# A change to a kernel

A Trainium2 kernel in raw Bass. Each change is traced through the code before it is run; then its result is given, and at the end why.

## The inputs

From the reference program:

~~~python
kernel_name = 'mk_audio_tower_d1_tok_audfeat1024_r4_dab1db'
~~~

The reference program's inputs, by name, type and shape:

~~~text
x: float32 [16, 128, 750]
L0_tok_W: float32 [256, 128]
L0_tok_b: float32 [256]
L0_attn_Wd: float32 [2, 256, 64]
L0_attn_bd: float32 [2, 64]
L0_attn_Wi: float32 [2, 256, 64]
L0_attn_bi: float32 [2, 64]
L0_attn_A_log: float32 [2, 64]
L0_attn_Wo: float32 [2, 64, 256]
L0_attn_bo: float32 [2, 256]
L0_attn_Ws: float32 [2, 64, 256]
L0_attn_bs: float32 [2, 256]
L0_attn_gamma: float32 [256]
L0_attn_beta: float32 [256]
L0_ffn_router_w: float32 [16, 256]
L0_ffn_correction_bias: float32 [16]
L0_ffn_gate_w: float32 [16, 256, 64]
L0_ffn_up_w: float32 [16, 256, 64]
L0_ffn_down_w: float32 [16, 64, 256]
L0_ffn_shared_gate_w: float32 [512, 256]
L0_ffn_shared_up_w: float32 [512, 256]
L0_ffn_shared_down_w: float32 [256, 512]
~~~

## The kernel

This version passes the check below. Parts that the changes do not touch are left out, as marked.

~~~python
from contextlib import ExitStack
import concourse.bass as bass
from concourse import mybir
F32 = mybir.dt.float32
F32R = mybir.dt.float32r
ALU = mybir.AluOpType
ACT = mybir.ActivationFunctionType
AX = mybir.AxisListType
CHAIN = {
    0.0: [(0, "y", (1, 0))],
    0.5: [(0, "y", (1, 1))],
    1.0: [(0, "ln2_stats", 1)],
    1.5: [(1, "ewma", 0)],
    2.0: [(0, "ln2_norm", 1)],
    2.5: [(1, "ewma", 1)],
    3.0: [(0, "x2t", (1, 0))],
    3.5: [(0, "x2t", (1, 1)), (1, "tok", 0)],
    4.0: [(0, "logit", 1), (1, "tok", 1)],
    4.5: [(0, "logit_t", 1), (1, "ln1_stats", 0)],
    5.0: [(1, "tok", 2)],
    5.5: [(1, "tok", 3), (0, "route_scores", 1)],
    6.5: [(1, "spread", 0), (0, "route_groups", 1)],
    7.0: [(0, "y", (2, 0))],
    7.5: [(0, "y", (2, 1)), (1, "ln1_stats", 1)],
    8.0: [(0, "route_pick", 1), (1, "spread", 1)],
    9.0: [(1, "pre", (0, 0)), (0, "route_weights", 1)],
    9.5: [(1, "tok", 4)],
    10.0: [(1, "tok", 5), (1, "ln1_stats", 2)],
    10.5: [(0, "comb_store", 1)],
    11.0: [(1, "spread", 2)],
    12.0: [(1, "pre", (0, 1))],
    12.5: [(0, "ln2_stats", 2)],
    13.5: [(0, "ln2_norm", 2)],
    14.0: [(1, "pre", (0, 2))],
    14.5: [(0, "x2t", (2, 0))],
    15.0: [(0, "x2t", (2, 1)), (1, "ssm_log", 0)],
    15.5: [(0, "logit", 2)],
    16.5: [(0, "logit_t", 2)],
    17.0: [(1, "ssm_decay", 0)],
    17.5: [(0, "route_scores", 2)],
    18.0: [(1, "ssm_scan", 0)],
    18.5: [(1, "split", (0, 0))],
    19.0: [(0, "route_groups", 2), (1, "split", (0, 1))],
    20.0: [(1, "carry", 0), (0, "route_pick", 2)],
    20.5: [(1, "pre", (1, 0))],
    21.0: [(1, "pre", (1, 1)), (0, "route_weights", 2)],
    21.5: [(1, "pre", (1, 2))],
    22.0: [(1, "ssm_log", 1)],
    22.5: [(0, "comb_store", 2)],
    23.5: [(1, "ssm_decay", 1)],
    24.5: [(1, "ssm_scan", 1)],
    25.0: [(1, "split", (1, 0))],
    25.5: [(1, "class_row", 0), (1, "residual", 0), (1, "split", (1, 1))],
    26.0: [(1, "residual", 1)],
    26.5: [(1, "y", (0, 0)), (1, "residual", 2)],
    27.0: [(1, "y", (0, 1)), (1, "residual", 3)],
    27.5: [(1, "ln2_stats", 0)],
    28.0: [(1, "residual", 4)],
    28.5: [(1, "ln2_norm", 0), (1, "residual", 5)],
    29.5: [(1, "x2t", (0, 0))],
    30.0: [(1, "x2t", (0, 1))],
    30.5: [(1, "logit", 0)],
    31.0: [(1, "logit_t", 0)],
    32.0: [(1, "route_scores", 0)],
    33.0: [(1, "route_groups", 0)],
    34.0: [(1, "route_pick", 0)],
    35.0: [(1, "route_weights", 0)],
    35.5: [(1, "comb_store", 0)],
}
PREPARE = {
    0.0: [("tokw", 0)],
    3.5: [("tokw", 1)],
    4.0: [("tokw", 2)],
    11.0: [("routed", 0)],
    12.0: [("softplus", 0)],
    13.5: [("routed", 1)],
    14.5: [("fold", 1)],
    14.6: [("fold", 2)],
    15.5: [("fold", 3), ("fold", 4), ("routed", 2), ("shared", 0)],
    16.5: [("shared", 1)],
    17.5: [("shared", 2), ("routed", 3)],
    20.2: [("shared", 3)],
    21.7: [("routed", 4)],
    22.5: [("shared", 4)],
    23.0: [("shared", 5)],
    24.0: [("routed", 5)],
    26.5: [("staged", 0)],
}
DEFERRED = {
    0.0: [("logit", 0)],
    0.5: [("logit_t", 0)],
    1.0: [("route_scores", 0)],
    1.5: [("route_groups", 0)],
    2.0: [("route_pick", 0)],
    2.5: [("route_weights", 0), ("comb_store", 0)],
}
def audio_tower_kernel(nc, x, tok_w, tok_b, wd, bd, wi, bi, a_log, wo, bo, ws, bs, router_w, corr_bias,
                       gate_w, up_w, down_w, sh_gate_w, sh_up_w, sh_down_w, out):
    B, C, T = x.shape
    D = tok_w.shape[0]
    N = wd.shape[2]
    E, _, H = gate_w.shape
    HS = sh_gate_w.shape[0]
    P = 128
    NP = B // 2
    TT = 500
    NT = 2 * T // TT
    TP = 125
    SUB = TT // TP
    NJ = NT * SUB
    KD = D // P
    MS = HS // P
    MR = E * H // P
    M = MS + MR
    NG, EG = 4, E // 4
    SLOTS = NT * M
    ALPHA = 0.1
    EPS = 1e-5
    BIG = 3e38
    RING = 4
    LAG = 2
    W_IN, W_FOLD = 6 + 1, 4 + 2 + 4 + 4 + 1
    assert C == P and D == 2 * P and 2 * N == P and 2 * H == P and 2 * T == NT * TT and M == 12
    with ExitStack() as ctx:
        def sb(name, shape, dt=F32):
            return ctx.enter_context(nc.sbuf_tensor(name, shape, dt))
        def ps(name, shape):
            return ctx.enter_context(nc.psum_tensor(name, shape, F32))
        def sem(name):
            return ctx.enter_context(nc.semaphore(name))
        gate_hi, gate_lo = (sb(f"gate_{s}", [P, KD, M * P], F32R) for s in ("hi", "lo"))
        up_hi, up_lo = (sb(f"up_{s}", [P, KD, M * P], F32R) for s in ("hi", "lo"))
        down_hi, down_lo = (sb(f"down_{s}", [P, M, D], F32R) for s in ("hi", "lo"))
        stage = sb("stage", [P, 2 * NJ * D])
        h_tok = stage[0:TP, 0:NJ * D].rearrange("p (j d) -> p j d", d=D)
        h2 = stage[0:TP, NJ * D:2 * NJ * D].rearrange("p (j d) -> p j d", d=D)
        x_in = sb("x_in", [P, 2, T])
        ew = sb("ew", [P, 2, T])
        ends10 = sb("ends10", [P, 2, 2])
        xn2 = sb("xn2", [TP, SUB, D])
        rb = sb("rb", [P, 2, TT])
        x_hi = sb("x_hi", [P, NT, KD, TT], F32R)
        x_lo = sb("x_lo", [P, NT, KD, TT], F32R)
        zt = sb("zt", [P, T])
        ut = sb("ut", [P, T])
        t1 = sb("t1", [P, T])
        t2 = sb("t2", [P, T])
        states = sb("states", [P, 2, T], F32R)
        blocks = sb("blocks", [P, 4, TT])
        sg, hid = blocks[:, 0:2, :], blocks[:, 2:4, :]
        hid_hi = sb("hid_hi", [P, 3, TT], F32R)
        hid_lo = sb("hid_lo", [P, 3, TT], F32R)
        cb = sb("cb", [P, RING, TT])
        rstd_dram = nc.dram_tensor("rstd_scratch", (NT, TT), F32, kind="Internal").ap()
        comb_dram = nc.dram_tensor("comb_scratch", (NT, E, TT), F32, kind="Internal").ap()
        ident = sb("ident", [P, P])
        tokwT = sb("tokwT", [P, D])
        f0 = sb("f0", [P, P])
        cb0 = sb("cb0", [P, 1])
        g_hi = sb("g_hi", [P, P], F32R)
        g_lo = sb("g_lo", [P, P], F32R)
        sbd = sb("sbd", [P, 2, P])
# ... lines 163 to 168 left out
        LO = 2 * E
# ... lines 170 to 181 left out
        rstd = [sb(f"rstd{n}", [TP, SUB]) for n in (1, 2)]
        logT = sb("logT", [P, TT])
        sc = sb("sc", [TP, SUB * E])
        sbias = sb("sbias", [TP, SUB * E])
# ... lines 186 to 206 left out
        wo_raw = t2[:, 0:D]
        spare_a = blocks[:, :, :].rearrange("p a n -> p (a n)")[:, MS * D:]
        spare_b = cb[:, :, :].rearrange("p a n -> p (a n)")[:, MS * D:]
        wos = spare_a[:, 0:2 * D].rearrange("p (o d) -> p o d", o=2)
        wdi1 = spare_a[:, 2 * D:3 * D].rearrange("p (k n) -> p k n", k=KD)
# ... lines 212 to 216 left out
        CH = E * H
        chunk = [stage[:, (NJ * D) + n * CH:(NJ * D) + (n + 1) * CH] for n in range(NT)]
        routed_parts = []
        for hi_t, lo_t in ((gate_hi, gate_lo), (up_hi, up_lo)):
            routed_parts += [(hi_t[:, k, HS:], lo_t[:, k, HS:]) for k in range(KD)]
        for m0 in (MS, MS + MR // 2):
            routed_parts.append(tuple(w[:, m0:m0 + MR // 2, :].rearrange("p m d -> p (m d)")
                                      for w in (down_hi, down_lo)))
        sh_a = blocks[:, :, :].rearrange("p a n -> p (a n)")[:, 0:MS * D]
        sh_b = cb[:, :, :].rearrange("p a n -> p (a n)")[:, 0:MS * D]
        sh_raw = [sh_a, sh_b, sh_a]
        g_ps = ps("g_ps", [P, 2, 512])
        u_ps = ps("u_ps", [P, 2, 512])
        ch_ps = ps("ch_ps", [P, 2, 512])
        d_ps = ps("d_ps", [P, SUB, D])
        fold_ps = [g_ps[:, 0, :], g_ps[:, 1, :], u_ps[:, 0, :], u_ps[:, 1, :],
                   d_ps[:, 0:2, :].rearrange("p j d -> p (j d)")]
        shared_ps = fold_ps + [d_ps[:, 2:4, :].rearrange("p j d -> p (j d)")]
        S = {name: sem(name) for name in (
            "x_in0", "x_in1", "zeroed", "zeroed_rw", "ones_done", "w_tok", "w_pre", "w_in", "w_fold", "w_routed0", "w_routed1", "w_routed2", "w_shared0",
            "w_shared1", "ident_done", "const_done", "fold_mm", "fold_ev", "wo_hi_done", "g_hi_done", "rw_hi_done", "spa", "spa_dve",
            "routed_hi", "routed_lo", "shared_mm", "shared_hi", "shared_lo",
            "ends_done", "scan_done", "ew_done", "tok_mm", "tok_ev", "st1", "aggr1", "rstd1", "rstd_st", "rb0", "rb1",
            "pre_mm", "z_ev", "u_ev", "abs_done", "relu_done", "exp_done", "ln_done",
            "delta_done", "decay_done", "drive_done", "ssm_done", "st_hi", "st_lo", "carry_mm", "carry_ev",
            "row_mm", "row_ev", "res_done", "y_mm", "y_ev", "st2", "aggr2", "rstd2", "xn2", "x2t_mm",
            "xhi_done", "xlo_done", "logit_mm", "logit_ev", "logt_mm", "logit_half", "logit_sum", "score_exp", "route", "comb_tr",
            "comb_st", "cb0", "cb1", "cb2", "cb3", "gate_mm", "up_mm", "down_mm", "silu_done", "t_done",
            "hid_done", "hi_done", "lo_done", "fin_done", "out0", "out1", "out2")}
        OUT = [S["out0"], S["out1"], S["out2"]]
        def nth(pair, per_pair, n):
            return pair * per_pair + n
        def wait(eng, name, value):
            if not (isinstance(value, int) and value <= 0):
                eng.wait_ge(S[name], value)
        def inc(ins, name):
            return ins.then_inc(S[name], 1)
        ZU = [1, 3, 4]
        ROUTE = {"scores": 0, "groups": 10, "pick": 18, "weights": 26}
        NROUTE = 30
        NAGGR = 7
        def reads_of(step, arg, pair):
            if step == "tok":
                return [("tok_ev", nth(pair, 6, arg + 1))]
            if step == "pre":
                v = nth(pair, 8, 4 * arg[0] + ZU[arg[1]])
                return [("z_ev", v), ("u_ev", v)]
            if step == "carry":
                return [("carry_ev", nth(pair, 1, 1))]
            if step == "class_row":
                return [("row_ev", nth(pair, 1, 1))]
            if step == "y":
                return [("y_ev", nth(pair, 6, 2 * arg[0] + arg[1] + 1))]
            if step == "x2t":
                return [("xlo_done", nth(pair, 6, 2 * arg[0] + arg[1] + 1))]
            if step == "logit":
                return [("logit_ev", nth(pair, 3, arg + 1))]
            if step == "logit_t":
                return [("logit_sum", nth(pair, 3, arg + 1))]
            return None
        PE_STEPS = ("tok", "pre", "carry", "class_row", "y", "x2t", "logit", "logit_t")
        in_order = [(which, step, arg) for at in sorted(CHAIN) for which, step, arg in CHAIN[at] if step in PE_STEPS]
        bank_of = {(step, arg): n % 2 for n, (_, step, arg) in enumerate(in_order)}
        last_in = [None, None]
        def ch(step, arg):
            return ch_ps[:, bank_of[step, arg], :]
        def banks_at_loop(pair):
            for which, step, arg in in_order:
                last_in[bank_of[step, arg]] = (step, arg, pair + which - 1)
        deferred = [s for at in DEFERRED for s in DEFERRED[at]]
        def chain_at(at, pair, have_next, have_this=True):
            if isinstance(pair, int) and pair == 0:
                for step, arg in DEFERRED.get(at, ()):
                    yield step, arg, 0
            for which, step, arg in CHAIN.get(at, ()):
                if not have_this and (step, arg) in deferred:
                    continue
                if which == 1 and have_next:
                    yield step, arg, pair + 1
                if which == 0 and have_this:
                    yield step, arg, pair
        def shared_part(n):
            if n < 2 * KD:
                pair_ = ((gate_hi, gate_lo), (up_hi, up_lo))[n // KD]
                return [w[:, n % KD, 0:HS].rearrange("p (m c) -> p m c", m=MS) for w in pair_]
            return [w[:, 0:MS, (n % KD) * P:(n % KD + 1) * P] for w in (down_hi, down_lo)]
        def shared_view(n):
            return shared_ps[n].rearrange("p (m c) -> p m c", m=MS)
        def pieces(s):
            got = []
            for b in range(2):
                lo, hi = max(s * TT, b * T), min((s + 1) * TT, (b + 1) * T)
                if lo < hi:
                    got.append((b, lo - b * T, hi - lo, lo - s * TT))
            return got
        def cols(j):
            return j // (NJ // 2), (j % (NJ // 2)) * TP
# ... lines 314 to 317 left out
        def _(sp):
            sp.dma_start(wraw, tok_w.rearrange("(k p) c -> p k c", p=P)).then_inc(S["w_tok"], 16)
            for b in range(2):
                sp.dma_start(x_in[:, b, :], x_v[0][:, b, :]).then_inc(S[f"x_in{b}"], 16)
            for o, a in enumerate((wd, wi)):
                sp.dma_start(wdi0[:, :, o * N:(o + 1) * N],
                             a[0].rearrange("(k p) n -> p k n", p=P)).then_inc(S["w_pre"], 16)
            for half in range(2):
                sp.dma_start(wo_raw[half * N:(half + 1) * N, :], wo[1]).then_inc(S["w_fold"], 16)
            for o, (a, b) in enumerate(((wo, ws), (ws, wo))):
                sp.dma_start(wos[0:N, o, :], a[0]).then_inc(S["w_fold"], 16)
                sp.dma_start(wos[N:P, o, :], b[0]).then_inc(S["w_fold"], 16)
            for o, a in enumerate((wd, wi)):
                sp.dma_start(wdi1[:, :, o * N:(o + 1) * N],
                             a[1].rearrange("(k p) n -> p k n", p=P)).then_inc(S["w_fold"], 16)
            sp.wait_ge(S["zeroed"], 1)
            for b in range(2):
                sp.dma_start(ws1[b * N:(b + 1) * N, b, :], ws[1]).then_inc(S["w_fold"], 16)
            def routed_chunk(n):
                sm = S[f"w_routed{n % NT}"]
                if n >= NT:
                    sp.wait_ge(S["routed_lo"], n - NT + 1)
                if n < 2 * KD:
                    src, k = (gate_w, up_w)[n // KD], n % KD
                    sp.dma_start(chunk[n % NT].rearrange("p (e h) -> p e h", e=E),
                                 src[:, k * P:(k + 1) * P, :].rearrange("e p h -> p e h")).then_inc(sm, 16)
                else:
                    m0 = (n - 2 * KD) * MR // 2
                    rows_ = down_w.rearrange("e h d -> (e h) d").rearrange("(m p) d -> p m d", p=P)
                    sp.dma_start(chunk[n % NT].rearrange("p (m d) -> p m d", d=D),
                                 rows_[:, m0:m0 + MR // 2, :]).then_inc(sm, 16)
            for n in range(NT):
                routed_chunk(n)
            for n, w in enumerate((sh_gate_w, sh_up_w)):
                sp.dma_start(sh_raw[n].rearrange("p (m c) -> p m c", m=MS),
                             w.rearrange("(m p) c -> p m c", p=P)).then_inc(S[f"w_shared{n}"], 16)
            def prepare(what, n):
                if what == "routed" and 1 <= n < NT:
                    routed_chunk(n - 1 + NT)
                    if n == NT - 1:
                        routed_chunk(n + NT)
                elif what == "shared" and n == KD:
                    sp.wait_ge(S["shared_mm"], KD)
                    sp.dma_start(sh_raw[2].rearrange("p (k n) -> p k n", k=KD),
                                 sh_down_w.rearrange("(k p) n -> p k n", p=P)).then_inc(S["w_shared0"], 16)
            def load_x(pair):
                wait(sp, "ew_done", nth(pair - 1, 2, 2))
                for b in range(2):
                    sp.dma_start(x_in[:, b, :], x_v[pair][:, b, :]).then_inc(S[f"x_in{b}"], 16)
            def store(pair, t):
                wait(sp, "fin_done", nth(pair, 2 * NT, 2 * t + 2))
                sp.dma_start(out_v[pair, t], h2[:, t * SUB:(t + 1) * SUB, :]).then_inc(OUT[t], 16)
            def spread(s, pair):
                wait(sp, "rstd1", nth(pair, NT, s + 1))
                sp.dma_start(rstd_dram[s].rearrange("(j p) -> p j", p=TP), rstd[0][:],
                             allow_slow_non_contiguous=True).then_inc(S["rstd_st"], 16)
                wait(sp, "rstd_st", nth(pair, 16 * NT, 16 * (s + 1)))
                sp.dma_start(rb[:, s % 2, :], rstd_dram[s].partition_broadcast(P)).then_inc(S[f"rb{s % 2}"], 16)
            def store_comb(t, pair):
                wait(sp, "comb_tr", nth(pair, NT, t + 1))
                for q in range(4):
                    n = min(32, TP - 32 * q)
                    sp.dma_start(comb_dram[t].rearrange("e (j p) -> e j p", p=TP)[:, :, 32 * q:32 * q + n],
                                 wT[32 * q:32 * q + E, :, 0:n]).then_inc(S["comb_st"], 16)
            def chain(step, arg, pair):
                if step == "comb_store":
                    store_comb(arg, pair)
                elif step == "spread":
                    spread(arg, pair)
            def load_comb(pair, t, m):
                if m == 0:
                    wait(sp, "comb_st", nth(pair, 64 * NT, 64 * (t + 1)))
                else:
                    wait(sp, "t_done", nth(pair, NT * MR, t * MR + m - RING + 1))
                for a in range(2):
                    sp.dma_start(cb[a * H:(a + 1) * H, m % RING, :],
                                 comb_dram[t, 2 * m + a].partition_broadcast(H)).then_inc(S[f"cb{m % RING}"], 16)
            def iteration(pair, have_next, first=False):
                if have_next:
                    load_x(pair + 1)
                for idx in range(SLOTS):
                    t, m = divmod(idx, M)
                    if first and idx == RING:
                        for ahead in range(RING):
                            load_comb(pair, t, ahead)
                    if m < MR and not (first and idx < RING):
                        load_comb(pair, t, m)
                    if m == 2 and idx > M:
                        store(pair, t - 1)
                    elif m == 2 and not first:
                        store(pair - 1, NT - 1)
                    for half in (0.0, 0.5):
                        for step, arg, of in chain_at(idx + half, pair, have_next):
                            chain(step, arg, of)
            for at in sorted({*CHAIN, *PREPARE}):
                for what, n in PREPARE.get(at, ()):
                    prepare(what, n)
                for step, arg, of in chain_at(at, -1, True, have_this=False):
                    chain(step, arg, of)
            iteration(0, True, first=True)
# ... lines 418 to 424 left out
        def _(pool):
# ... lines 426 to 429 left out
            def prepare(what, n):
                if what == "routed":
                    hi_p, lo_p = routed_parts[n]
                    pool.wait_ge(S["routed_hi"], n + 1)
                    inc(pool.tensor_tensor(lo_p, chunk[n % NT], hi_p.bitcast(F32), ALU.subtract), "routed_lo")
            def chain(step, arg, pair):
                if step == "ewma":
                    wait(pool, "scan_done", nth(pair, 4, 2 * arg + 2))
                    inc(pool.tensor_tensor(ew[:, arg, :], ew[:, arg, :], x_in[:, arg, :], ALU.add), "ew_done")
                elif step in ("ln1_stats", "ln2_stats"):
                    n = int(step[2]) - 1
                    wait(pool, f"aggr{n + 1}", nth(pair, NT * NAGGR, NAGGR * (arg + 1)))
                    if n == 0:
                        wait(pool, "rstd_st", nth(pair, 16 * NT, 16 * arg))
                    else:
                        wait(pool, "xn2", nth(pair, 3, arg))
# ... lines 446 to 451 left out
            def ffn(pair, idx):
                wait(pool, "hi_done", nth(pair, SLOTS, idx + 1))
                wait(pool, "down_mm", nth(pair, SLOTS, idx - 2))
                inc(pool.tensor_tensor(hid_lo[:, idx % 3, :], hid[:, idx % 2, :],
                                       hid_hi[:, idx % 3, :].bitcast(F32), ALU.subtract), "lo_done")
            def iteration(pair, have_next):
                for idx in range(SLOTS):
                    for half in (0.0, 0.5):
                        for step, arg, of in chain_at(idx + half, pair, have_next):
                            chain(step, arg, of)
                    ffn(pair, idx)
# ... lines 463 to 474 left out
        def _(act):
            act.dma_start(tokb_bc[:], tok_b.partition_broadcast(TP)).then_inc(S["w_tok"], 16)
            act.dma_start(tokb_col[:, :].unsqueeze(2), tok_b.rearrange("(k p a) -> p k a", p=P, a=1),
                          allow_slow_non_contiguous=True).then_inc(S["w_pre"], 16)
            for half in (vecs[0:N, :], vecs[N:P, :]):
                for n, a in enumerate((bd, bi, a_log)):
                    act.dma_start(half[:, 2 * n:2 * n + 2], a.rearrange("l n -> n l"),
                                  allow_slow_non_contiguous=True).then_inc(S["w_in"], 16)
            act.dma_start(corr_bc[:], corr_bias.partition_broadcast(TP)).then_inc(S["w_in"], 16)
            for n, (a, dst) in enumerate(((bo, brow[:]), (bs, rows[:, 0, :]))):
                act.dma_start(bcol[:, :, n:n + 1], a[0].rearrange("(k p a) -> p k a", p=P, a=1),
                              allow_slow_non_contiguous=True).then_inc(S["w_fold"], 16)
                act.dma_start(dst, a[1].partition_broadcast(TP)).then_inc(S["w_fold"], 16)
            act.dma_start(rraw, router_w[:, :]).then_inc(S["w_fold"], 16)
            def prepare(what, n):
                if what == "softplus":
                    act.wait_ge(S["w_in"], 16 * W_IN)
                    inc(act.activation(spt[:, 0:2], vecs[:, 4:6], ACT.Abs), "spa")
                    act.wait_ge(S["spa"], 1)
                    inc(act.activation(spt[:, 2:4], spt[:, 0:2], ACT.Exp, scale=-1.0), "spa")
                    act.wait_ge(S["spa"], 2)
                    inc(act.activation(spt[:, 0:2], spt[:, 2:4], ACT.Ln, bias=1.0), "spa")
                elif what == "routed":
                    act.wait_ge(S[f"w_routed{n % NT}"], 16 * (n // NT + 1))
                    inc(act.activation(routed_parts[n][0], chunk[n % NT], ACT.Copy), "routed_hi")
                elif what == "shared":
                    act.wait_ge(S["shared_mm"], n + 1)
                    inc(act.activation(shared_part(n)[0], shared_view(n), ACT.Copy), "shared_hi")
# ... lines 503 to 549 left out
            def ffn(pair, idx):
                wait(act, "gate_mm", nth(pair, SLOTS, idx + 1))
                wait(act, "hid_done", nth(pair, SLOTS, idx - 1))
                inc(act.activation(sg[:, idx % 2, :], g_ps[:, idx % 2, 0:TT], ACT.Silu), "silu_done")
            def ffn_hi(pair, idx):
                wait(act, "hid_done", nth(pair, SLOTS, idx + 1))
                wait(act, "down_mm", nth(pair, SLOTS, idx - 2))
                inc(act.activation(hid_hi[:, idx % 3, :], hid[:, idx % 2, :], ACT.Copy), "hi_done")
            def iteration(pair, have_next):
                for idx in range(SLOTS):
                    for step, arg, of in chain_at(idx + 0.0, pair, have_next):
                        chain(step, arg, of)
                    ffn(pair, idx)
                    for step, arg, of in chain_at(idx + 0.5, pair, have_next):
                        chain(step, arg, of)
                    ffn_hi(pair, idx)
# ... lines 566 to 575 left out
        def _(dve):
# ... lines 577 to 584 left out
            def prepare(what, n):
# ... lines 586 to 640 left out
                elif what == "softplus":
# ... lines 642 to 646 left out
                    inc(dve.tensor_scalar(nspa[:], spt[:, 2:4], -1.0, None, ALU.mult), "spa_dve")
                elif what == "shared":
                    dve.wait_ge(S["shared_hi"], n + 1)
                    hi_p, lo_p = shared_part(n)
                    inc(dve.tensor_tensor(lo_p, shared_view(n), hi_p.bitcast(F32), ALU.subtract), "shared_lo")
                elif what == "staged":
                    dve.wait_ge(S["routed_lo"], 2 * NT)
            def routed(ins, pair, tile, n):
                inc(ins, "route")
                wait(dve, "route", nth(pair, 3 * NROUTE, NROUTE * tile + n))
            def chain(step, arg, pair):
                if step == "ewma":
                    b = arg
                    wait(dve, f"x_in{b}", nth(pair, 16, 16))
                    inc(dve.tensor_scalar(ends10[:, b, :], x_in[:, b, 0:T:T - 1], 1.0 / ALPHA, None, ALU.mult),
                        "ends_done")
                    wait(dve, "ends_done", nth(pair, 2, b + 1))
                    wait(dve, "tok_mm", nth(pair - 1, 6, 3 * (b + 1)))
                    wait(dve, "pre_mm", nth(pair - 1, 6, 3))
                    decay = c09[:, 0:1].broadcast_to([P, T])
                    inc(dve.tensor_tensor_scan(ew[:, b, :], decay, x_in[:, b, :], ends10[:, b, 0:1],
                                               ALU.mult, ALU.add), "scan_done")
                    wait(dve, "scan_done", nth(pair, 4, 2 * b + 1))
                    inc(dve.tensor_tensor_scan(x_in[:, b, T - 1::-1], decay, x_in[:, b, T - 1::-1],
                                               ends10[:, b, 1:2], ALU.mult, ALU.add), "scan_done")
                elif step == "tok":
                    wait(dve, "tok_mm", nth(pair, 6, arg + 1))
                    wait(dve, "y_ev", nth(pair - 1, 6, arg + 1))
                    hv = h_tok[:, 2 * arg:2 * arg + 2, :]
                    inc(dve.tensor_tensor(hv, ch(step, arg)[0:TP, :].rearrange("p (j d) -> p j d", d=D),
                                          tokb_bc[:, :].unsqueeze(1).broadcast_to([TP, 2, D]), ALU.add), "tok_ev")
                    wait(dve, "tok_ev", nth(pair, 6, arg + 1))
                    if arg % 2 == 0:
                        wait(dve, "aggr1", nth(pair, NT * NAGGR, NAGGR * (arg // 2)))
                    for j in range(2):
                        inc(dve.bn_stats(stats[0][:, (2 * arg + j) % SUB, :], hv[:, j, :]), "st1")
                elif step in ("ln1_stats", "ln2_stats"):
                    n = int(step[2]) - 1
                    wait(dve, f"st{n + 1}", nth(pair, NJ, SUB * (arg + 1)))
                    wait(dve, "rstd1" if n == 0 else "xn2", nth(pair, 3, arg))
                    st, sq, a = stats[n], halves[n], f"aggr{n + 1}"
                    v0 = NAGGR * arg
                    inc(dve.tensor_tensor(mv[n][:, :, 0], st[:, :, 1], st[:, :, 4], ALU.add), a)
                    inc(dve.tensor_tensor(sq[:, :, 0], st[:, :, 1], st[:, :, 4], ALU.subtract), a)
                    inc(dve.tensor_tensor(sq[:, :, 1], st[:, :, 2], st[:, :, 5], ALU.add), a)
                    wait(dve, a, nth(pair, NT * NAGGR, v0 + 3))
                    inc(dve.tensor_scalar(mv[n][:, :, 0], mv[n][:, :, 0], 0.5, None, ALU.mult), a)
                    inc(dve.scalar_tensor_tensor(sq[:, :, 0], sq[:, :, 0], 0.25, sq[:, :, 0], ALU.mult, ALU.mult), a)
                    inc(dve.tensor_scalar(sq[:, :, 1], sq[:, :, 1], 1.0 / D, EPS, ALU.mult, ALU.add), a)
                    wait(dve, a, nth(pair, NT * NAGGR, v0 + 6))
                    inc(dve.tensor_tensor(mv[n][:, :, 1], sq[:, :, 1], sq[:, :, 0], ALU.add), a)
                elif step == "ln2_norm":
                    wait(dve, "rstd2", nth(pair, 3, arg + 1))
                    wait(dve, "x2t_mm", nth(pair, 6, 2 * arg))
                    for j in range(SUB):
                        last = dve.tensor_scalar(xn2[:, j, :], h2[:, arg * SUB + j, :], mv[1][:, j, 0:1],
                                                 rstd[1][:, j:j + 1], ALU.subtract, ALU.mult)
                    inc(last, "xn2")
                elif step == "pre":
                    layer, s = arg
                    wait(dve, "pre_mm", nth(pair, 6, 3 * layer + s + 1))
                    wait(dve, "ssm_done", nth(pair, 2, layer))
                    if layer == 0:
                        wait(dve, f"rb{s % 2}", nth(pair, 16 * (2 - s % 2), 16 * (s // 2 + 1)))
                    for b, c0, n, at in pieces(s):
                        for dst, src, name in ((zt, slice(0, N), "z_ev"), (ut, slice(N, P), "u_ev")):
                            out_, in_ = dst[b * N:(b + 1) * N, c0:c0 + n], ch(step, arg)[src, at:at + n]
                            if layer == 0:
                                inc(dve.scalar_tensor_tensor(out_, in_, cb0[src, :], rb[src, s % 2, at:at + n],
                                                             ALU.add, ALU.mult), name)
                            elif name == "u_ev":
                                inc(dve.tensor_copy(out_, in_), name)
                elif step == "ssm_log":
                    bz = vecs[:, 0:1] if arg == 0 else bias1s[:, 0:1]
                    wait(dve, "z_ev", nth(pair, 8, 4 * arg + 4))
                    if arg == 1:
                        wait(dve, "carry_ev", nth(pair, 1, 1))
                    inc(dve.tensor_scalar(t2[:], zt[:], bz, 0.0, ALU.add, ALU.max), "relu_done")
                elif step == "ssm_decay":
                    wait(dve, "ln_done", nth(pair, 2, arg + 1))
                    wait(dve, "relu_done", nth(pair, 2, arg + 1))
                    inc(dve.tensor_tensor(t2[:], t1[:], t2[:], ALU.add), "delta_done")
                    bu = vecs[:, 2:3] if arg == 0 else bias1s[:, 1:2]
                    wait(dve, "delta_done", nth(pair, 2, arg + 1))
                    wait(dve, "u_ev", nth(pair, 8, 4 * arg + 4))
                    inc(dve.scalar_tensor_tensor(ut[:], ut[:], bu, t2[:], ALU.add, ALU.mult), "drive_done")
                elif step == "ssm_scan":
                    wait(dve, "decay_done", nth(pair, 2, arg + 1))
                    wait(dve, "drive_done", nth(pair, 2, arg + 1))
                    inc(dve.tensor_tensor_scan(t1[:], zt[:], ut[:], 0.0,
                                               ALU.mult, ALU.add), "ssm_done")
                elif step == "split":
                    layer, b = arg
                    own, other = slice(b * N, (b + 1) * N), slice((1 - b) * N, (2 - b) * N)
                    wait(dve, "st_hi", nth(pair, 4, 2 * layer + b + 1))
                    inc(dve.tensor_tensor(states[other, b, :], t1[own, :], states[own, b, :].bitcast(F32), ALU.subtract),
                        "st_lo")
                elif step == "carry":
                    wait(dve, "carry_mm", nth(pair, 1, 1))
                    inc(dve.tensor_tensor(bias1s[:], ch(step, arg)[:, 0:2], bias1[:], ALU.add), "carry_ev")
                elif step == "class_row":
                    wait(dve, "row_mm", nth(pair, 1, 1))
                    wait(dve, "res_done", nth(pair - 1, 6, 6))
                    inc(dve.tensor_tensor(rows[:], ch(step, arg)[0:TP, :].rearrange("p (b d) -> p b d", b=2),
                                          brow[:, :].unsqueeze(1).broadcast_to([TP, 2, D]), ALU.add), "row_ev")
                elif step == "y":
# ... lines 753 to 755 left out
                    wait(dve, "res_done", nth(pair, 6, 2 * t + q + 1))
                    if not (isinstance(pair, int) and pair == 0):
                        dve.wait_ge(OUT[t], nth(pair, 16, 0))
                    hv = h2[:, j:j + 2, :]
# ... lines 760 to 764 left out
                    for n in range(2):
                        inc(dve.bn_stats(stats[1][:, 2 * q + n, :], hv[:, n, :]), "st2")
                elif step == "x2t":
                    t, k = arg
                    wait(dve, "xhi_done", nth(pair, 6, 2 * t + k + 1))
                    inc(dve.tensor_tensor(x_lo[:, t, k, :], ch(step, arg)[:, 0:TT], x_hi[:, t, k, :].bitcast(F32),
                                          ALU.subtract), "xlo_done")
                elif step == "logit_t":
                    wait(dve, "logt_mm", nth(pair, 3, arg + 1))
                    wait(dve, "route", nth(pair, 3 * NROUTE, NROUTE * arg))
# ... lines 775 to 778 left out
                    inc(dve.tensor_tensor(sc[:, :].rearrange("p (j e) -> p j e", e=E), both[:, :, 0:E],
                                          sc[:, :].rearrange("p (j e) -> p j e", e=E), ALU.add), "logit_sum")
                elif step == "route_scores":
                    base = ROUTE["scores"]
                    wait(dve, "score_exp", nth(pair, 3, arg + 1))
# ... lines 784 to 848 left out
            def ffn(pair, idx):
                t, m = divmod(idx, M)
                if m >= MS:
# ... lines 852 to 855 left out
                    inc(dve.tensor_tensor(sg[:, idx % 2, :], sg[:, idx % 2, :], cb[:, r % RING, :], ALU.mult), "t_done")
                    wait(dve, "t_done", nth(pair, NT * MR, t * MR + m - MS + 1))
                else:
                    wait(dve, "silu_done", nth(pair, SLOTS, idx + 1))
# ... lines 860 to 863 left out
            def finish(pair, t):
                wait(dve, "down_mm", nth(pair, SLOTS, M * (t + 1)))
                for q in range(2):
                    hv = h2[:, t * SUB + 2 * q:t * SUB + 2 * q + 2, :]
                    inc(dve.tensor_tensor(hv, d_ps[0:TP, 2 * q:2 * q + 2, :], hv, ALU.add), "fin_done")
            def iteration(pair, have_next, first=False):
                for idx in range(SLOTS):
                    for half in (0.0, 0.5):
                        for step, arg, of in chain_at(idx + half, pair, have_next):
                            chain(step, arg, of)
                    ffn(pair, idx)
                    if idx % M == 1 and idx > M:
                        finish(pair, idx // M - 1)
                    elif idx == 1 and not first:
                        finish(pair - 1, NT - 1)
# ... lines 879 to 889 left out
        def _(pe):
            pe.wait_ge(S["ident_done"], 2)
            def prepare(what, n):
                if what == "tokw":
                    bank = fold_ps[n]
                    if n == 0:
                        pe.wait_ge(S["w_tok"], 32)
                        for k in range(KD):
                            last = pe.transpose(bank[:, k * P:(k + 1) * P], wraw[:, k, :], ident[:])
                    elif n == 1:
                        pe.wait_ge(S["w_pre"], 48)
                        pe.wait_ge(S["ones_done"], 1)
                        for k in range(KD):
                            last = pe.matmul(bank[:, 0:P], ones, wdi0[:, k, :], start=(k == 0), stop=(k == KD - 1))
                    else:
                        pe.wait_ge(S["fold_ev"], 2)
                        for k in range(KD):
                            pe.matmul(bank[:, 0:P], wraw[:, k, :], wdi0[:, k, :], start=(k == 0), stop=(k == KD - 1))
                        for k in range(KD):
                            last = pe.matmul(bank[:, P:P + 1], wdi0[:, k, :], tokb_col[:, k:k + 1],
                                             start=(k == 0), stop=(k == KD - 1))
                    inc(last, "fold_mm")
                elif what == "fold":
                    bank = fold_ps[n]
                    if n == 1:
                        pe.wait_ge(S["w_fold"], 16 * W_FOLD)
                        pe.wait_ge(S["fold_ev"], 4)
                        for o in range(2):
                            for k in range(KD):
                                last = pe.transpose(bank[:, (2 * o + k) * P:(2 * o + k + 1) * P],
                                                    wos[:, o, k * P:(k + 1) * P], ident[:])
                    elif n == 2:
                        pe.wait_ge(S["fold_ev"], 5)
                        for o in range(2):
                            for k in range(KD):
                                last = pe.matmul(bank[:, o * P:(o + 1) * P], wosT[:, o, k, :], wdi1[:, k, :],
                                                 start=(k == 0), stop=(k == KD - 1))
                    elif n == 3:
                        pe.wait_ge(S["fold_ev"], 6)
                        for k in range(KD):
                            last = pe.matmul(bank[:, 0:1], wdi1[:, k, :], bsum[:, k:k + 1],
                                             start=(k == 0), stop=(k == KD - 1))
                    else:
                        for k in range(KD):
                            last = pe.transpose(bank[:, k * E:(k + 1) * E], rraw[:, k * P:(k + 1) * P],
                                                ident[0:E, 0:E])
                    inc(last, "fold_mm")
                elif what == "shared":
                    pe.wait_ge(S["fold_ev"], 11)
                    pe.wait_ge(S[f"w_shared{n // KD % 2}"], 16 * (n // (2 * KD) + 1))
                    raw, k = sh_raw[n // KD], n % KD
                    for m in range(MS):
                        a = (raw.rearrange("p (m c) -> p m c", m=MS)[:, m, k * P:(k + 1) * P] if n < 2 * KD
                             else raw.rearrange("p (k n) -> p k n", k=KD)[:, k, m * P:(m + 1) * P])
                        last = pe.transpose(shared_ps[n][:, m * P:(m + 1) * P], a, ident[:])
                    inc(last, "shared_mm")
            def chain(step, arg, pair):
# ... lines 947 to 953 left out
                if step == "tok":
                    if arg % 3 == 0:
                        wait(pe, "ew_done", nth(pair, 2, arg // 3 + 1))
                    for n in range(2):
                        b, c0 = cols(2 * arg + n)
# ... lines 959 to 968 left out
                elif step == "pre":
                    layer, s = arg
                    if layer == 0:
                        wait(pe, "ew_done", nth(pair, 2, 1 if s == 0 else 2))
                    else:
                        wait(pe, "st_lo", nth(pair, 4, 1 if s == 0 else 2))
                    for b, c0, n, at in pieces(s):
                        if layer == 0:
# ... lines 977 to 994 left out
                elif step == "y":
                    t, q = arg
                    wait(pe, "st_lo", nth(pair, 4, 3 if t == 0 else 4))
                    for n in range(2):
                        b, c0 = cols(t * SUB + 2 * q + n)
# ... lines 1000 to 1030 left out
                def product(bank, hi_w, lo_w):
                    ms = slice(m * P, (m + 1) * P)
                    for k in range(KD):
                        for n, (w, xx) in enumerate(((hi_w, x_hi), (hi_w, x_lo), (lo_w, x_hi))):
                            last = pe.matmul(bank, w[:, k, ms], xx[:, t, k, :], start=(k == 0 and n == 0),
                                             stop=(k == KD - 1 and n == 2))
                    return last
# ... lines 1038 to 1045 left out
            def iteration(pair, have_next, first=False):
                for idx in range(SLOTS):
                    for step, arg, of in chain_at(idx + 0.0, pair, have_next):
                        chain(step, arg, of)
                    ffn(pair, idx, list(chain_at(idx + 0.5, pair, have_next)))
                    if idx >= LAG:
                        down(pair, idx - LAG)
                    elif not first:
                        down(pair - 1, SLOTS + idx - LAG)
# ... lines 1055 to 1067 left out
_INS = ["x", "L0_tok_W", "L0_tok_b", "L0_attn_Wd", "L0_attn_bd", "L0_attn_Wi", "L0_attn_bi", "L0_attn_A_log",
# ... lines 1069 to 1071 left out
def kernel(**inputs):
# ... lines 1073 to 1078 left out
    for name in _INS:
        a = _np.ascontiguousarray(inputs[name])
        arrays[f"in_{name}_dram"] = a
        args.append(nc.dram_tensor(f"in_{name}_dram", a.shape, _mybir.dt.from_np(a.dtype), kind="ExternalInput").ap())
    shape = (inputs["x"].shape[0], inputs["x"].shape[2], inputs["L0_tok_W"].shape[0])
    args.append(nc.dram_tensor("out_0_dram", shape, _mybir.dt.float32, kind="ExternalOutput").ap())
# ... lines 1085 to 1088 left out
~~~

## The check

Each version is built for the chip and then run in the instruction-level simulator with its race detector on. The run must end, and the outputs must be finite and agree with the reference within bounds. A version can fail by a data race, a semaphore race, a deadlock, NaN or inf, wrong values, a read of memory that it has not written, or a refusal by the build. The simulator fills memory that was never written with NaN and refuses most reads of bytes that still belong to an earlier tile.

## Change 1, to the kernel above

~~~diff
--- before.py
+++ after.py
@@ -7,92 +7,91 @@
 ACT = mybir.ActivationFunctionType
 AX = mybir.AxisListType
 CHAIN = {
-    0.0: [(0, "y", (1, 0))],
-    0.5: [(0, "y", (1, 1))],
-    1.0: [(0, "ln2_stats", 1)],
     1.5: [(1, "ewma", 0)],
-    2.0: [(0, "ln2_norm", 1)],
+    2.0: [(0, "y", (1, 0))],
     2.5: [(1, "ewma", 1)],
-    3.0: [(0, "x2t", (1, 0))],
-    3.5: [(0, "x2t", (1, 1)), (1, "tok", 0)],
-    4.0: [(0, "logit", 1), (1, "tok", 1)],
-    4.5: [(0, "logit_t", 1), (1, "ln1_stats", 0)],
-    5.0: [(1, "tok", 2)],
-    5.5: [(1, "tok", 3), (0, "route_scores", 1)],
-    6.5: [(1, "spread", 0), (0, "route_groups", 1)],
-    7.0: [(0, "y", (2, 0))],
-    7.5: [(0, "y", (2, 1)), (1, "ln1_stats", 1)],
-    8.0: [(0, "route_pick", 1), (1, "spread", 1)],
-    9.0: [(1, "pre", (0, 0)), (0, "route_weights", 1)],
-    9.5: [(1, "tok", 4)],
-    10.0: [(1, "tok", 5), (1, "ln1_stats", 2)],
-    10.5: [(0, "comb_store", 1)],
-    11.0: [(1, "spread", 2)],
+    3.0: [(0, "y", (1, 1))],
+    3.5: [(0, "ln2_stats", 1)],
+    4.0: [(1, "tok", 0)],
+    4.5: [(1, "tok", 1), (0, "ln2_norm", 1)],
+    5.0: [(1, "ln1_stats", 0)],
+    5.5: [(1, "tok", 2)],
+    6.0: [(1, "tok", 3), (1, "spread", 0)],
+    6.5: [(1, "ln1_stats", 1), (0, "x2t", (1, 0))],
+    7.0: [(0, "x2t", (1, 1))],
+    7.5: [(1, "tok", 4), (0, "logit", 1)],
+    8.0: [(1, "tok", 5), (1, "spread", 1)],
+    8.5: [(1, "ln1_stats", 2), (0, "logit_t", 1)],
+    9.0: [(0, "route_scores", 1)],
+    9.5: [(0, "route_groups", 1)],
+    10.0: [(1, "spread", 2)],
+    10.5: [(0, "route_pick", 1)],
+    11.0: [(0, "route_weights", 1)],
+    11.5: [(0, "comb_store", 1), (1, "pre", (0, 0))],
     12.0: [(1, "pre", (0, 1))],
-    12.5: [(0, "ln2_stats", 2)],
-    13.5: [(0, "ln2_norm", 2)],
-    14.0: [(1, "pre", (0, 2))],
-    14.5: [(0, "x2t", (2, 0))],
-    15.0: [(0, "x2t", (2, 1)), (1, "ssm_log", 0)],
-    15.5: [(0, "logit", 2)],
-    16.5: [(0, "logit_t", 2)],
-    17.0: [(1, "ssm_decay", 0)],
-    17.5: [(0, "route_scores", 2)],
-    18.0: [(1, "ssm_scan", 0)],
-    18.5: [(1, "split", (0, 0))],
-    19.0: [(0, "route_groups", 2), (1, "split", (0, 1))],
-    20.0: [(1, "carry", 0), (0, "route_pick", 2)],
-    20.5: [(1, "pre", (1, 0))],
-    21.0: [(1, "pre", (1, 1)), (0, "route_weights", 2)],
-    21.5: [(1, "pre", (1, 2))],
-    22.0: [(1, "ssm_log", 1)],
-    22.5: [(0, "comb_store", 2)],
-    23.5: [(1, "ssm_decay", 1)],
-    24.5: [(1, "ssm_scan", 1)],
-    25.0: [(1, "split", (1, 0))],
-    25.5: [(1, "class_row", 0), (1, "residual", 0), (1, "split", (1, 1))],
-    26.0: [(1, "residual", 1)],
-    26.5: [(1, "y", (0, 0)), (1, "residual", 2)],
-    27.0: [(1, "y", (0, 1)), (1, "residual", 3)],
-    27.5: [(1, "ln2_stats", 0)],
-    28.0: [(1, "residual", 4)],
-    28.5: [(1, "ln2_norm", 0), (1, "residual", 5)],
-    29.5: [(1, "x2t", (0, 0))],
-    30.0: [(1, "x2t", (0, 1))],
-    30.5: [(1, "logit", 0)],
-    31.0: [(1, "logit_t", 0)],
-    32.0: [(1, "route_scores", 0)],
-    33.0: [(1, "route_groups", 0)],
-    34.0: [(1, "route_pick", 0)],
-    35.0: [(1, "route_weights", 0)],
-    35.5: [(1, "comb_store", 0)],
+    12.5: [(0, "y", (2, 0))],
+    13.0: [(0, "y", (2, 1)), (1, "pre", (0, 2))],
+    13.5: [(0, "ln2_stats", 2), (1, "ssm_log", 0)],
+    14.5: [(0, "ln2_norm", 2)],
+    15.0: [(1, "ssm_decay", 0)],
+    16.0: [(0, "x2t", (2, 0)), (1, "ssm_scan", 0)],
+    16.5: [(0, "x2t", (2, 1)), (1, "split", (0, 0))],
+    17.0: [(1, "split", (0, 1))],
+    17.5: [(0, "logit", 2)],
+    18.0: [(1, "carry", 0)],
+    18.5: [(1, "pre", (1, 0)), (0, "logit_t", 2)],
+    19.0: [(1, "pre", (1, 1))],
+    19.5: [(1, "pre", (1, 2)), (0, "route_scores", 2)],
+    20.0: [(1, "ssm_log", 1)],
+    20.5: [(0, "route_groups", 2)],
+    21.5: [(0, "route_pick", 2)],
+    22.0: [(1, "ssm_decay", 1)],
+    22.5: [(0, "route_weights", 2)],
+    23.0: [(0, "comb_store", 2)],
+    23.5: [(1, "ssm_scan", 1)],
+    24.0: [(1, "split", (1, 0))],
+    24.5: [(1, "class_row", 0), (1, "residual", 0), (1, "split", (1, 1))],
+    25.0: [(1, "residual", 1)],
+    25.5: [(1, "y", (0, 0)), (1, "residual", 2)],
+    26.0: [(1, "y", (0, 1)), (1, "residual", 3)],
+    26.5: [(1, "ln2_stats", 0)],
+    27.0: [(1, "residual", 4)],
+    27.5: [(1, "ln2_norm", 0), (1, "residual", 5)],
+    28.5: [(1, "x2t", (0, 0))],
+    29.0: [(1, "x2t", (0, 1))],
+    29.5: [(1, "logit", 0)],
+    30.5: [(1, "logit_t", 0)],
+    31.0: [(1, "route_scores", 0)],
+    32.0: [(1, "route_groups", 0)],
+    33.0: [(1, "route_pick", 0)],
+    34.0: [(1, "route_weights", 0)],
+    35.0: [(1, "comb_store", 0)],
 }
 PREPARE = {
     0.0: [("tokw", 0)],
-    3.5: [("tokw", 1)],
-    4.0: [("tokw", 2)],
-    11.0: [("routed", 0)],
+    4.0: [("tokw", 1)],
+    4.5: [("tokw", 2)],
+    10.5: [("loads", 0)],
     12.0: [("softplus", 0)],
-    13.5: [("routed", 1)],
-    14.5: [("fold", 1)],
-    14.6: [("fold", 2)],
-    15.5: [("fold", 3), ("fold", 4), ("routed", 2), ("shared", 0)],
-    16.5: [("shared", 1)],
+    12.5: [("fold", 1)],
+    14.0: [("fold", 2), ("routed", 0)],
+    14.5: [("fold", 3), ("fold", 4), ("routed", 1)],
+    15.5: [("shared", 0), ("routed", 2)],
+    16.2: [("shared", 1)],
     17.5: [("shared", 2), ("routed", 3)],
-    20.2: [("shared", 3)],
-    21.7: [("routed", 4)],
-    22.5: [("shared", 4)],
-    23.0: [("shared", 5)],
-    24.0: [("routed", 5)],
-    26.5: [("staged", 0)],
+    18.2: [("shared", 3)],
+    20.5: [("routed", 4)],
+    21.5: [("shared", 4), ("shared", 5)],
+    23.0: [("routed", 5)],
+    25.5: [("staged", 0)],
 }
 DEFERRED = {
-    0.0: [("logit", 0)],
-    0.5: [("logit_t", 0)],
-    1.0: [("route_scores", 0)],
-    1.5: [("route_groups", 0)],
-    2.0: [("route_pick", 0)],
-    2.5: [("route_weights", 0), ("comb_store", 0)],
+    0.5: [("logit", 0)],
+    1.0: [("logit_t", 0)],
+    1.5: [("route_scores", 0)],
+    2.0: [("route_groups", 0)],
+    2.5: [("route_pick", 0)],
+    3.0: [("route_weights", 0), ("comb_store", 0)],
 }
 def audio_tower_kernel(nc, x, tok_w, tok_b, wd, bd, wi, bi, a_log, wo, bo, ws, bs, router_w, corr_bias,
                        gate_w, up_w, down_w, sh_gate_w, sh_up_w, sh_down_w, out):
@@ -138,7 +137,7 @@
         ew = sb("ew", [P, 2, T])
         ends10 = sb("ends10", [P, 2, 2])
         xn2 = sb("xn2", [TP, SUB, D])
-        rb = sb("rb", [P, 2, TT])
+        rb = sb("rb", [P, NT, TT])
         x_hi = sb("x_hi", [P, NT, KD, TT], F32R)
         x_lo = sb("x_lo", [P, NT, KD, TT], F32R)
         zt = sb("zt", [P, T])
@@ -236,7 +235,7 @@
             "x_in0", "x_in1", "zeroed", "zeroed_rw", "ones_done", "w_tok", "w_pre", "w_in", "w_fold", "w_routed0", "w_routed1", "w_routed2", "w_shared0",
             "w_shared1", "ident_done", "const_done", "fold_mm", "fold_ev", "wo_hi_done", "g_hi_done", "rw_hi_done", "spa", "spa_dve",
             "routed_hi", "routed_lo", "shared_mm", "shared_hi", "shared_lo",
-            "ends_done", "scan_done", "ew_done", "tok_mm", "tok_ev", "st1", "aggr1", "rstd1", "rstd_st", "rb0", "rb1",
+            "ends_done", "scan_done", "ew_done", "tok_mm", "tok_ev", "st1", "aggr1", "rstd1", "rstd_st", "rb0", "rb1", "rb2",
             "pre_mm", "z_ev", "u_ev", "abs_done", "relu_done", "exp_done", "ln_done",
             "delta_done", "decay_done", "drive_done", "ssm_done", "st_hi", "st_lo", "carry_mm", "carry_ev",
             "row_mm", "row_ev", "res_done", "y_mm", "y_ev", "st2", "aggr2", "rstd2", "xn2", "x2t_mm",
@@ -346,16 +345,16 @@
                     rows_ = down_w.rearrange("e h d -> (e h) d").rearrange("(m p) d -> p m d", p=P)
                     sp.dma_start(chunk[n % NT].rearrange("p (m d) -> p m d", d=D),
                                  rows_[:, m0:m0 + MR // 2, :]).then_inc(sm, 16)
-            for n in range(NT):
-                routed_chunk(n)
-            for n, w in enumerate((sh_gate_w, sh_up_w)):
-                sp.dma_start(sh_raw[n].rearrange("p (m c) -> p m c", m=MS),
-                             w.rearrange("(m p) c -> p m c", p=P)).then_inc(S[f"w_shared{n}"], 16)
             def prepare(what, n):
-                if what == "routed" and 1 <= n < NT:
-                    routed_chunk(n - 1 + NT)
-                    if n == NT - 1:
-                        routed_chunk(n + NT)
+                if what == "loads":
+                    for n in range(NT):
+                        routed_chunk(n)
+                    for n, w in enumerate((sh_gate_w, sh_up_w)):
+                        sp.dma_start(sh_raw[n].rearrange("p (m c) -> p m c", m=MS),
+                                     w.rearrange("(m p) c -> p m c", p=P)).then_inc(S[f"w_shared{n}"], 16)
+                elif what == "routed" and n >= NT - 1 and n + 1 < 2 * NT:
+                    for ahead in ((NT, n + 1) if n == NT - 1 and NT != n + 1 else (n + 1,)):
+                        routed_chunk(ahead)
                 elif what == "shared" and n == KD:
                     sp.wait_ge(S["shared_mm"], KD)
                     sp.dma_start(sh_raw[2].rearrange("p (k n) -> p k n", k=KD),
@@ -372,7 +371,7 @@
                 sp.dma_start(rstd_dram[s].rearrange("(j p) -> p j", p=TP), rstd[0][:],
                              allow_slow_non_contiguous=True).then_inc(S["rstd_st"], 16)
                 wait(sp, "rstd_st", nth(pair, 16 * NT, 16 * (s + 1)))
-                sp.dma_start(rb[:, s % 2, :], rstd_dram[s].partition_broadcast(P)).then_inc(S[f"rb{s % 2}"], 16)
+                sp.dma_start(rb[:, s, :], rstd_dram[s].partition_broadcast(P)).then_inc(S[f"rb{s}"], 16)
             def store_comb(t, pair):
                 wait(sp, "comb_tr", nth(pair, NT, t + 1))
                 for q in range(4):
@@ -707,12 +706,12 @@
                     wait(dve, "pre_mm", nth(pair, 6, 3 * layer + s + 1))
                     wait(dve, "ssm_done", nth(pair, 2, layer))
                     if layer == 0:
-                        wait(dve, f"rb{s % 2}", nth(pair, 16 * (2 - s % 2), 16 * (s // 2 + 1)))
+                        wait(dve, f"rb{s}", nth(pair, 16, 16))
                     for b, c0, n, at in pieces(s):
                         for dst, src, name in ((zt, slice(0, N), "z_ev"), (ut, slice(N, P), "u_ev")):
                             out_, in_ = dst[b * N:(b + 1) * N, c0:c0 + n], ch(step, arg)[src, at:at + n]
                             if layer == 0:
-                                inc(dve.scalar_tensor_tensor(out_, in_, cb0[src, :], rb[src, s % 2, at:at + n],
+                                inc(dve.scalar_tensor_tensor(out_, in_, cb0[src, :], rb[src, s, at:at + n],
                                                              ALU.add, ALU.mult), name)
                             elif name == "u_ev":
                                 inc(dve.tensor_copy(out_, in_), name)
~~~

### Trace

1. The hunks in order.
 - `CHAIN`, `PREPARE` and `DEFERRED` are rewritten. This touches the issue order on all five engines, the alternation of the two `ch_ps` banks through `bank_of`, and every semaphore of the chain steps.
 - `rb` grows from `[P, 2, TT]` to `[P, NT, TT]`, that is, from 4000 to 6000 bytes per partition.
 - The semaphore `rb2` is added.
 - The SP loads of routed chunks 0..2 and the shared raws move into `prepare("loads")`, and the chunk look-ahead changes.
 - `spread` writes `rb[:, s, :]` and increments `rb{s}`.
 - DVE `pre` waits on `rb{s}` for `nth(pair, 16, 16)` and reads `rb[src, s, ...]`.

2. `rb` slots. SP issues `sp.dma_start(rb[:, s, :], ...).then_inc(S[f"rb{s}"], 16)` once per s and pair. With NT = 3, s runs over 0, 1, 2, and the names `rb0`, `rb1`, `rb2` all exist. For pair 0 the wait is 16, for pair 1 it is 32, and each semaphore gets exactly 16 per pair, so the counts match. Does spread 2 (10.0) overwrite something that pre (0,0) (11.5) still needs? It has its own slot now, so no. For the next pair, the write waits for `rstd1`, which follows `aggr1` from DVE `ln1_stats`, issued after the previous pair's `pre` on the same queue. The Trainium skill's VectorE page warns that consecutive ops without a wait are not a data fence. Here, though, `ssm_decay` waits for `z_ev`- and `u_ev`-derived counts (`wait(dve, "u_ev", nth(pair, 8, 4 * arg + 4))`), which cover those readers.

3. Space. T = 750. Printed tiles: gate, up and down weights 73728; `stage` 24576; `x_in` and `ew` 12000; `xn2` 4096; `rb` 6000; `x_hi` and `x_lo` 24000; `zt`, `ut`, `t1`, `t2` 12000; `states` 6000; `blocks` 8000; `hid_hi` and `hid_lo` 12000; `cb` 8000. These give 190400 bytes, and the small printed ones add about 6 KB. The remaining tiles are in lines left out, so the total cannot be formed. The growth is 2000 bytes.

4. Chunk look-ahead. `loads` at 10.5 issues chunks 0, 1, 2. At routed 2 (15.5), `NT != n + 1` is 3 != 3, false, so only chunk 3 is issued, with a wait for `routed_lo` >= 1. Pool's routed 0 is at 14.0, which supplies it. Routed 3 (17.5) issues chunk 4 with a wait for 2, and routed 4 (20.5) issues chunk 5 with a wait for 3. At routed 5, `n + 1 < 6` is false. Each of the six chunks is loaded once. The shared down load at 17.5 waits for `shared_mm` >= 2, and PE gives those at 15.5 and 16.2.

5. `t2` in the prologue. `wo_raw = t2[:, 0:D]` holds raw weights, and `ssm_log` writes `t2`. Formerly fold 1 and fold 2 (14.5, 14.6) both preceded `ssm_log` at 15.0. Now fold 2 is at 14.0 and `ssm_log` at 13.5. Is `wo_raw` read in fold 2? The DVE `prepare` lines for fold are left out, so this stays open and carries no verdict.

6. LayerNorm 1 order. `tok` 0, 1 come at 4.0, 4.5 and `ln1_stats` 0 at 5.0. `tok` 2 at 5.5 waits for `aggr1` 7, given at 5.0. `tok` 3 is at 6.0 and `ln1_stats` 1 at 6.5. `tok` 4 at 7.5 waits for `aggr1` 14, given at 6.5. `ln1_stats` 2 follows at 8.5. The statistics are consistent.

7. The other wait in `tok`: `wait(dve, "y_ev", nth(pair - 1, 6, arg + 1))`. In the prologue the chain runs for pair 0, so the value is -6 + arg + 1 <= 0 and the wait is skipped. In iteration 0, `(1, "tok", arg)` runs with pair 1, so the value is arg + 1. Does each find its `y` already issued?
 - `y` (0,0) and (0,1) of pair 0 come from the prologue at 25.5 and 26.0: `y_ev` = 2.
 - `y` (1,0) at 2.0 gives 3, and `y` (1,1) at 3.0 gives 4.
 - `tok` 0 to 3 (4.0 to 6.0) need 1 to 4: met.
 - `tok` 4 at 7.5 needs 5. The fifth count belongs to `y` (2,0), which is now at 12.5.
 - `tok` 5 at 8.0 needs 6, which belongs to `y` (2,1) at 13.0.
 Formerly `y` (2,0) and (2,1) were at 7.0 and 7.5, before `tok` 4 at 9.5.

8. Could `y_ev` reach 5 some other way? The increment's own line lies among the left-out lines of DVE `y`. The numbering is fixed by `reads_of`, which gives `("y_ev", nth(pair, 6, 2 * arg[0] + arg[1] + 1))`, so value 5 marks the bank of `y` (2,0) as read. DVE's `y` adds into `h2` and runs `bn_stats` on it. DVE issues in order, so a wait at 7.5 blocks the queue and `y` at 12.5 is never issued.

9. Would an evacuation on another engine save it? It would need PE's `y` (2,0) product at 12.5. PE steps alternate two banks in the order tok 4, logit 1, tok 5, so tok 5 takes tok 4's bank, whose reader is `tok_ev` 5. DVE has not produced that count, being stopped before the add. PE's exact bank wait is in lines left out, but the DVE block does not depend on it.

10. Is the iteration reached? `iteration(0, True, first=True)` is printed with `have_next` true, so pair 1's `tok` 4 is issued unconditionally. No schedule avoids the block. It is a self-wait on one in-order queue.

11. Ranking. The certain fault is DVE in iteration 0, slot 7.5, waiting for `y_ev` >= 5 with only 4 given before it. The `t2` order in step 5 and the unseen space total are only possible faults, though either would come earlier. The forecast is a hang.

Verdict before the run: it deadlocks (chance of passing: 3 in 100).

### Result

The version deadlocked.

~~~text
DeadlockException: Deadlock detected!
simulate(): machine quiescent with 26 timeline(s) still parked — deadlock:
  Core 0: DVE waits for an instruction of its own.
  The program has branches, so an instruction said to be still to come may never run.
  Core 0: DVE is stuck at I-2574 (TensorTensor, kernel.py:675): y_ev (Sem159) is 4 and must be >= 5. DVE I-2713 (TensorTensor, kernel.py:759) would add 1, but comes 86 instructions after this wait, 
~~~

## Trying a fix

Step 7 found this fault: the stuck TensorTensor at line 675 is tok 4's write of `h_tok`, with `y_ev` at 4 where 5 is needed. I-2713, line 759, belongs to the later `y`. The message is cut after "86 instructions after this wait,". Tok 5 has the same slip.

~~~diff
--- before.py
+++ after.py
@@ -19,7 +19,7 @@
     6.0: [(1, "tok", 3), (1, "spread", 0)],
     6.5: [(1, "ln1_stats", 1), (0, "x2t", (1, 0))],
-    7.0: [(0, "x2t", (1, 1))],
+    7.0: [(0, "x2t", (1, 1)), (0, "y", (2, 0))],
     7.5: [(1, "tok", 4), (0, "logit", 1)],
-    8.0: [(1, "tok", 5), (1, "spread", 1)],
+    8.0: [(0, "y", (2, 1)), (1, "tok", 5), (1, "spread", 1)],
     8.5: [(1, "ln1_stats", 2), (0, "logit_t", 1)],
     9.0: [(0, "route_scores", 1)],
@@ -30,6 +30,5 @@
     11.5: [(0, "comb_store", 1), (1, "pre", (0, 0))],
     12.0: [(1, "pre", (0, 1))],
-    12.5: [(0, "y", (2, 0))],
-    13.0: [(0, "y", (2, 1)), (1, "pre", (0, 2))],
+    13.0: [(1, "pre", (0, 2))],
     13.5: [(0, "ln2_stats", 2), (1, "ssm_log", 0)],
     14.5: [(0, "ln2_norm", 2)],
~~~

Now `y` (2,0) at 7.0 precedes tok 4 at 7.5, and `y` (2,1) precedes tok 5 within 8.0, so counts 5 and 6 come first. `ln2_stats` 1 at 3.5 still precedes both. No slot holds more than two PE steps and the total stays 32, so the banks still alternate over the loop. A later fault in the unreached schedule, such as a race on `rb`, may have been hidden; a pass is likely. Chance of passing: 80 in 100.

The patched version passed the check.

The pass confirms that both `y` steps issued ahead of tok 4 and tok 5 supply the counts those waits need, and the check found no second fault in the patched version, which was not run on a chip. PE's bank waits and parts of DVE's `y` stand in lines left out, so that the moved steps keep their banks and buffers safe rests on the pass. It cures the fault with the waits unchanged, giving up only the late places 12.5 and 13.0. Tok 4 and 5 could instead move behind 13.0, but `ln1_stats` 2, `pre` (0,2) and the steps that wait for it, such as `ssm_log` 0, would have to follow.

## Why change 1 failed

The deciding rule is that an in-order engine cannot wait for its own later increment. The Trainium skill's TensorE page gives the VectorE queue as strict FIFO, so a chip would hang too (not run). Before the change, `tok` 4 stood at 9.5 and `tok` 5 at 10.0, behind `y` (2,0) at 7.0 and (2,1) at 7.5, so both waits were met.

The trace in hindsight. The forecast of a hang was right; steps 7 and 8 decided it. One number is false. Step 9 says "whose reader is `tok_ev` 5. DVE has not produced that count"; for pair 1 the count is 6 + 5 = 11, and 5 was already passed in pair 0. Step 9 also leaned on PE's left-out bank wait, but the finding did not need it. Step 8's increment line was left out, and the message names a DVE TensorTensor for it. The doubts of steps 3 and 5 are settled for the simulator: the patched version keeps the larger `rb`, `ssm_log` 0 at 13.5 and fold 2 at 14.0, and it builds and passes.

To carry over. When a schedule table moves steps on an in-order engine, evaluate each step's waits with real numbers, those on the previous pair's counts included, and check that every increment it needs from that same engine is issued earlier there.
